# A change to a kernel

A Trainium2 kernel in raw Bass. Each change is traced through the code before it is run; then its result is given, and at the end why.

## The inputs

From the reference program:

~~~python
kernel_name = 'mk_macaron_d2_jaxref_r8_82a42d'
~~~

The reference program's inputs, by name, type and shape:

~~~text
L0_attn_x: float32 [8, 1024, 128]
L0_attn_Wq: float32 [128, 128]
L0_attn_Wk: float32 [128, 128]
L0_attn_Wv: float32 [128, 128]
L0_attn_Wo: float32 [128, 128]
L0_ffn_router_w: float32 [8, 128]
L0_ffn_lora_down: float32 [8, 16, 128]
L0_ffn_lora_up: float32 [8, 128, 16]
L1_attn_W_DQ: float32 [128, 32]
L1_attn_b_DQ: float32 [32]
L1_attn_W_UQ: float32 [32, 1024]
L1_attn_b_UQ: float32 [1024]
L1_attn_W_DKV: float32 [128, 32]
L1_attn_b_DKV: float32 [32]
L1_attn_W_UK: float32 [32, 1024]
L1_attn_b_UK: float32 [1024]
L1_attn_W_UV: float32 [32, 1024]
L1_attn_b_UV: float32 [1024]
L1_attn_W_QR: float32 [32, 256]
L1_attn_b_QR: float32 [256]
L1_attn_W_KR: float32 [128, 32]
L1_attn_b_KR: float32 [32]
L1_attn_W_O: float32 [1024, 128]
L1_attn_b_O: float32 [128]
L1_ffn_weight: float32 [128, 128]
L1_ffn_bias: float32 [128]
~~~

## The kernel

This version passes the check below. Parts that the changes do not touch are left out, as marked.

~~~python
import itertools
from contextlib import ExitStack
import numpy as np
import concourse.bass as bass
from concourse import mybir
F32 = mybir.dt.float32
F32R = mybir.dt.float32r
BF16 = mybir.dt.bfloat16
F8 = mybir.dt.float8e4
I32 = mybir.dt.int32
ALU = mybir.AluOpType
ACT = mybir.ActivationFunctionType
AX_X = mybir.AxisListType.X
P = 128
B, T, C = 8, 1024, 128
NT = T // P
HALF = T // 2
# ... lines 18 to 20 left out
H0, D0 = 16, 8
NB = T // W
HB = NB // 2
REP = 4
QUADS = H0 // 4
# ... lines 26 to 33 left out
NH, DK, DC, DR = 8, 128, 32, 32
KR = DC + DR
QR = 3 * DC
QUARTER = T // 4
# ... lines 38 to 41 left out
    def up(self, key):
        self.n += 1
        self.value[key] = self.n
        return self.sem, 1
    def at(self, key):
        return self.sem, self.value.get(key, 1)
# ... lines 48 to 55 left out
        self.engine, self.seen = engine, {}
    def wait_ge(self, sem, value):
        if self.seen.get(sem.name, 0) < value:
            self.seen[sem.name] = value
            self.engine.wait_ge(sem, value)
# ... lines 61 to 86 left out
NORM_PLACES = 16
# ... lines 88 to 98 left out
def y_at(stage, b):
    return NORMS.index((stage, b)) % 2
# ... lines 101 to 113 left out
        before = had.get(j)
# ... lines 115 to 117 left out
        kind, hb, _ = item
# ... lines 119 to 129 left out
        hb, m = divmod(n, HB)
        after, m = divmod(n + 10, HB)
# ... lines 132 to 158 left out
Q_BUFS, P_BUFS = 3, 8
def low_rank_plan():
# ... lines 161 to 168 left out
        before = had.get(j)
# ... lines 170 to 186 left out
    while g < NT * U + 26 or running or waiting:
# ... lines 188 to 195 left out
        if r == (12 if b < B else 7) and 1 <= b <= B:
            waiting[0:0] = [("proj", b - 1, i) for i in range(2)]
# ... lines 198 to 217 left out
def build_program(nc, x_in, w128, w_mla, w_out_window, w33, w1, consts, out):
    ctx = ExitStack()
    with ctx:
        def sb(name, shape, dt, where=ctx):
            return where.enter_context(nc.sbuf_tensor(name, shape, dt))
        def new_sem(name):
            return ctx.enter_context(nc.semaphore(name))
        counts = []
        def signal(name):
            counts.append(Count(new_sem(name)))
            return counts[-1]
        pair = [ctx.enter_context(nc.psum_tensor(f"pair{i}", [P, 1024], F32)) for i in range(4)]
        def bank(j):
            return pair[j // 2][:, (j % 2) * 512:(j % 2) * 512 + 512]
# ... lines 232 to 239 left out
        mv = sb("mv", [P, NORM_PLACES, NT, 2], F32)
        veps = sb("veps", [P, NORM_PLACES, NT], F32)
        rstd = sb("rstd", [P, NORM_PLACES, NT], F32)
# ... lines 243 to 269 left out
        at = [0]
# ... lines 271 to 291 left out
        once = sb("once", [P, 2, 2, HALF], F32R, win)
        rows_mem = nc.dram_tensor("rows_mem", (2, 4, REP, D0, QUADS, HALF), F32, kind="Internal").ap()
# ... lines 294 to 302 left out
        Wm = sb("Wm", list(w_mla.shape), F32)
        at[0] = 0
# ... lines 305 to 315 left out
        w_out = sb("w_out", [P, 2, C], F32, low)
# ... lines 317 to 330 left out
        prob1 = sb("prob1", [P, P_BUFS, 1024], F32, low)
        c_tq, c_xd = (prob1[:, i:i + 2, :].rearrange("p k (b n) -> p k b n", n=QB) for i in (0, 2))
        c_xdT = prob1[:, 4:6, :]
        first_y_m = prob1[:, 6, :].rearrange("p (t c) -> p t c", c=C)
# ... lines 335 to 337 left out
        o_inv = sb("o_inv", [P, 2, QUARTER], F32, low)
        o_norm = sb("o_norm", [P, 2, QUARTER], F32, low)
        o_allT = yT[:, 4:8, :].rearrange("p b c -> p (b c)")[:, 0:2 * 2 * T].rearrange(
            "p (k g q) -> p k g q", k=2, g=2)
        w_raw = yT[0:QR + 2, 2:4, :].rearrange("p b c -> p (b c)")[:, 0:NH * (KR + 1)].rearrange(
            "p (h i) -> p h i", h=NH)
        key_sum = w_mix[:, :, :].rearrange("p b c -> p (b c)"), Wm[:, 0:T]
        d_tile, d_turned = yT[:, 2, 0:T].rearrange("p (b k) -> p b k", k=QB), yT[:, 3, 0:T]
        d_q8, d_amax = sb("d_q8", [P, nb, QB], F8, low), sb("d_amax", [P, nb], F32, low)
        d_scale, d_rscale = sb("d_scale", [P, nb], F32, low), sb("d_rscale", [P, nb], F32, low)
        low.close()
        K_BANKS, PVB, ROW_BANKS = (0, 1, 2), 3, (4, 5, 6)
        S_BANKS, T_BANKS, MX_BANK, O_BANK = (0, 1), (2, 3), 4, 5
        const_landed = new_sem("const_landed"), 16
        weights_landed = new_sem("weights_landed"), 64
        q_moved = new_sem("even_queries_moved"), new_sem("odd_queries_moved")
        k_moved = new_sem("even_keys_moved"), new_sem("odd_keys_moved")
        bounced = new_sem("query_rows_in_memory"), new_sem("key_rows_in_memory")
        last_rows_stored = new_sem("last_rows_in_memory"), 16 * 8
        mx_moved = new_sem("even_maxima_moved"), new_sem("odd_maxima_moved")
        mla_landed = new_sem("mla_weights_landed"), 16
        x_landed = [(new_sem(f"x{b}_landed"), 16) for b in range(B)]
        s_out = new_sem("out_stored")
        set_dve, set_pool = signal("setup_by_dve"), signal("setup_by_pool")
        stats_done, mv_done, rstd_done = signal("norm_stats"), signal("norm_mv"), signal("norm_rstd")
        mean_done = signal("norm_mean_negated")
        y_dve, y_act = signal("norm_y_by_dve"), signal("norm_y_by_act")
# ... lines 365 to 371 left out
        def y_ready(e, stage, b):
            e.wait_ge(*y_act.at((stage, b)))
            if stage == "c":
                e.wait_ge(*y_dve.at((stage, b)))
# ... lines 376 to 394 left out
        def y_free(stage, b):
            before = y_before(stage, b)
            if before is None:
                return None
            if before[0] in "cd":
                return scaled.at(before)
            return turned.at((*before, 1))
        def norm_scale(e, stage, b, first, last):
            k = norm_at(stage, b)
            e.wait_ge(*rstd_done.at((stage, b)))
            e.wait_ge(*y_free(stage, b))
# ... lines 406 to 408 left out
            ins.then_inc(*y_dve.up((stage, b)))
        def norm_pool(e, stage, b, offset=False):
            k = norm_at(stage, b)
            e.wait_ge(*mv_done.at((stage, b)))
            e.tensor_scalar(veps[:, k, :], mv[:, k, :, 1], LN_EPS, None, ALU.add).then_inc(*mean_done.up((stage, b, 0)))
            e.wait_ge(*mean_done.at((stage, b, 0)))
            e.tensor_tensor(rstd[:, k, :], veps[:, k, :], halfneg[:, :], ALU.pow).then_inc(*rstd_done.up((stage, b)))
            if offset:
                e.tensor_scalar(mean_neg[:, k, :], mv[:, k, :, 0], -1.0, None, ALU.mult).then_inc(
                    *mean_done.up((stage, b, 1)))
                e.wait_ge(*mean_done.at((stage, b, 1)))
                e.wait_ge(*rstd_done.at((stage, b)))
                e.tensor_tensor(mean_neg[:, k, :], mean_neg[:, k, :], rstd[:, k, :], ALU.mult).then_inc(
# ... lines 422 to 424 left out
        def norm_scale_act(e, stage, b, first, last):
            k = norm_at(stage, b)
            if first == 0:
                e.wait_ge(*mean_done.at((stage, b, 2)))
                if y_free(stage, b):
                    e.wait_ge(*y_free(stage, b))
# ... lines 431 to 439 left out
        first_landed = new_sem("first_rows_of_a"), new_sem("first_rows_of_b")
# ... lines 441 to 463 left out
        def pe_first_turn(e, L):
# ... lines 465 to 467 left out
            e.matmul(bank(4)[:, 0:B], first_y[:, :], eye[0:B, 0:B], start=True, stop=True,
                     skip_group_check=True).then_inc(*first_turned.up(L))
        def pe_logits(e, L):
            e.wait_ge(*weights_landed)
            e.wait_ge(*gate_steps.at((L, "yT")))
            e.matmul(bank(4)[0:B, P:P + E], first_yT[:, :], router, start=True, stop=True,
                     skip_group_check=True).then_inc(*logits_done.up(L))
        def pe_spread_gates(e, L):
            e.wait_ge(*gate_steps.at((L, "wide")))
            e.matmul(gate_bank(L), g_wide[:, :, :].rearrange("b e r -> b (e r)"), eye[0:B, 0:B],
                     start=True, stop=True, skip_group_check=True).then_inc(*spread_gates.up(L))
# ... lines 479 to 482 left out
        def pe_mix_weights(e, L, first=0, last=B):
            if L == "b":
                e.wait_ge(*exps.at(2 * PAIRS - 1))
            for b in range(first, last):
                e.wait_ge(*up_done.at((L, b)))
                e.matmul(weight_bank(L, b // 4)[:, (b % 4) * C:(b % 4 + 1) * C], lora_down, up_gated[:, b % 2, :],
                         start=True, stop=True, skip_group_check=True).then_inc(*mixed.up((L, b)))
# ... lines 490 to 537 left out
        def pool_first_rstd(e, L):
            e.wait_ge(*gate_steps.at((L, "mv")))
# ... lines 540 to 553 left out
        def dve_first_statistics(e, L):
# ... lines 555 to 557 left out
            e.bn_aggr(first_mv[:, :], first_stats[:, :]).then_inc(*gate_steps.up((L, "mv")))
# ... lines 559 to 561 left out
        def dve_first_y(e, L):
            e.wait_ge(*first_inverse.at((L, 1)))
            e.tensor_scalar(first_y[:, :], first_rows[:, :], first_mv[:, 0:1], first_rstd[:, 1:2], ALU.subtract,
                            ALU.mult).then_inc(*gate_steps.up((L, "y")))
# ... lines 566 to 568 left out
        def dve_choose_experts(e, L):
# ... lines 570 to 574 left out
            e.scalar_tensor_tensor(out=eq1, in0=logit, scalar=top[:, 0:1], in1=expert_rank,
                                   op0=ALU.is_equal, op1=ALU.mult).then_inc(*gate_steps.up((L, "eq1")))
# ... lines 577 to 586 left out
            e.tensor_tensor(d_, top2[:, 0:1], top[:, 0:1], ALU.subtract).then_inc(*gate_steps.up((L, "d")))
            e.scalar_tensor_tensor(out=eq2, in0=rest, scalar=top2[:, 0:1], in1=expert_rank,
                                   op0=ALU.is_equal, op1=ALU.mult).then_inc(*gate_steps.up((L, "eq2")))
# ... lines 590 to 593 left out
        def dve_weigh_experts(e, L):
# ... lines 595 to 599 left out
            e.tensor_tensor(g2, g1, e_, ALU.mult).then_inc(*gate_steps.up((L, "g2")))
            e.tensor_scalar(ga, sel1, g1, None, ALU.mult).then_inc(*gate_steps.up((L, "ga")))
# ... lines 602 to 616 left out
        def dve_up_gated(e, L, first, last):
            for b in range(first, last):
                if b >= 2:
                    e.wait_ge(*mixed.at((L, b - 2)))
                e.tensor_scalar(up_gated[:, b % 2, :], lora_up, gate_col[:, b:b + 1], None,
                                ALU.mult).then_inc(*up_done.up((L, b)))
# ... lines 623 to 676 left out
        def pe_window_part(e, item, j, before):
# ... lines 678 to 685 left out
            elif kind == "once":
                e.wait_ge(*featured.at(("w", b, 1)))
                e.matmul(bank(j), w_qk[i], yT[:, b % 2, W + half * HALF:W + (half + 1) * HALF], start=True,
                         stop=True, skip_group_check=True).then_inc(*part_pe.up(item))
            elif kind == "v":
                for t in range(4):
                    c0 = W + half * HALF + t * P
                    ins = e.matmul(bank(j)[:, t * P:(t + 1) * P], yT[:, b % 2, c0:c0 + P], wv, start=True, stop=True,
                                   skip_group_check=True)
# ... lines 695 to 701 left out
            else:
                e.wait_ge(*part_act.at(("out", 2 * hb + 1, 0)))
                for t in range(4):
                    ins = e.matmul(bank(j)[:, t * C:(t + 1) * C],
                                   oT[:, t // 2, t % 2 * 2:t % 2 * 2 + 2, :].rearrange("p m w -> p (m w)"), Wo[:, :],
                                   start=True, stop=True, skip_group_check=True)
                ins.then_inc(*part_pe.up(item))
        def act_window_part(e, item, j):
            kind, hb, i = item
            b, half = divmod(hb, 2)
            if kind == "turn":
                e.wait_ge(*turned.at(("w", hb, i)))
                e.activation(yT[:, hb % 2, W + i * HALF:W + (i + 1) * HALF], bank(j), ACT.Copy).then_inc(
                    *featured.up(("w", hb, i)))
                return
            e.wait_ge(*part_pe.at(item))
            if kind == "once":
                if hb:
                    e.wait_ge(bounced[i], 128 * hb)
                e.activation(once[:, i, 0, :], bank(j), ACT.Copy, scale=(SCALE0, 1.0)[i]).then_inc(*part_act.up(item))
            elif kind == "v":
                if hb >= 2:
                    e.wait_ge(*weighed.at(HB * (hb - 1) // 2 - 1))
                tiles = bank(j).rearrange("p (t g v) -> p t g v", t=4, g=G)
                e.activation(vals[:, hb % 2, 1::2, :, 0:2 * D0], tiles, ACT.Copy)
                e.activation(vals[W:P, hb % 2, 0::2, :, 0:2 * D0], tiles[0:W], ACT.Copy)
                ins = e.activation(vals[0:W, hb % 2, 2::2, :, 0:2 * D0], tiles[W:P, 0:3], ACT.Copy)
                if half == 0:
                    if hb:
                        e.wait_ge(*weighed.at(HB * (hb - 1) // 2))
                    ins = e.activation(vals[0:W, 1, 0, :, 0:2 * D0], tiles[W:P, 3], ACT.Copy)
                ins.then_inc(*part_act.up(item))
            elif kind == "out":
                if hb >= 2:
                    e.wait_ge(*part_pe.at(("proj", hb // 2 - 1, 0)))
# ... lines 737 to 742 left out
        def dve_window_part(e, item, j):
            kind, hb, i = item
            if kind == "once":
                e.wait_ge(*part_act.at(item))
                e.scalar_tensor_tensor(out=once[:, i, 1, :], in0=bank(j), scalar=(SCALE0, 1.0)[i],
                                       in1=once[:, i, 0, :], op0=ALU.mult, op1=ALU.subtract).then_inc(
                    *part_dve.up(item))
            elif kind == "proj":
# ... lines 751 to 758 left out
        def moved(hb, i):
            return (q_moved, k_moved)[i][hb % 2], (16 * 4, 16)[i] * (hb // 2 + 1)
        def sync_spread(e, hb, i):
            if hb:
                e.wait_ge(*moved(hb - 1, i))
            e.wait_ge(*part_act.at(("once", hb, i)))
            e.wait_ge(*part_dve.at(("once", hb, i)))
            for h in range(4):
                rows = slice(h * REP * D0, (h + 1) * REP * D0)
                into = rows_mem[i, h].rearrange(("(x y) d q c -> y (d q) x c", "(x y) d q c -> x (d q) y c")[i], x=2)
                e.dma_start(into[0], once[rows, i].bitcast(F32)).then_inc(bounced[i], 16)
                e.dma_start(into[1, :, 0], once[rows, i, 0].bitcast(F32)).then_inc(bounced[i], 16)
        def sync_gather(e, hb, i):
            b, half = divmod(hb, 2)
            e.wait_ge(*last_rows_stored)
            if i == 0:
                if hb < QUERY_BUFS:
                    e.wait_ge(*set_pool.at(("slots", hb)))
                else:
                    e.wait_ge(*key_rows.at(2 * HB * (hb - QUERY_BUFS + 1) - 1))
            elif b >= 2:
                e.wait_ge(*key_rows.at(2 * HB * (2 * (b - 2) + 2) - 1))
            e.wait_ge(bounced[i], 128 * (hb + 1))
            if i:
                e.dma_start(keys[:, b % 2, :, W + half * HALF:W + (half + 1) * HALF].bitcast(F32),
                            rows_mem[1].rearrange("h p d q c -> (h p d) q c")).then_inc(k_moved[hb % 2], 16)
                return
            for h in range(4):
                e.dma_start(queries[h * REP * D0:(h + 1) * REP * D0, hb % QUERY_BUFS, :, :, h % 2, :].bitcast(F32).rearrange(
                    "p q n w -> p (q n) w"),
                    rows_mem[0, h].rearrange("p d q (n w) -> (p d) (q n) w", w=W)).then_inc(q_moved[hb % 2], 16)
        def sync_last_rows(e):
            e.wait_ge(*set_pool.at("last rows"))
            for i in range(2):
                for h in range(4):
                    e.dma_start(rows_mem[i, h, REP - 1].rearrange("d q c -> (d q) c"),
# ... lines 795 to 843 left out
        def pe_window_key_rows(e, n):
# ... lines 845 to 855 left out
            for r in range(2):
                rows = slice(64 * r, 64 * r + 64)
                e.matmul(key_row_bank(n, r).rearrange("p (q k) -> p q k", q=QUADS),
                         mask_bf[rows, 1 if half == m == 0 else 0, :],
                         both_rows[rows, :].unsqueeze(1).broadcast_to([W, QUADS, P]), start=True, stop=False,
                         skip_group_check=True)
            for q in range(QUADS):
                for r in range(2):
                    rows = slice(64 * r, 64 * r + 64)
# ... lines 865 to 890 left out
        def pe_window_scores(e, n):
# ... lines 892 to 899 left out
            for r in range(2):
                rows = slice(64 * r, 64 * r + 64)
# ... lines 902 to 904 left out
            for q in range(QUADS):
                for r in range(2):
                    rows = slice(64 * r, 64 * r + 64)
                    ins = e.matmul(bank(S_BANKS[r])[:, q * P:(q + 1) * P],
                                   queries[rows, hb % QUERY_BUFS, q, m].rearrange("p s w -> p (s w)"),
                                   keys[rows, b % 2, q, k0:k0 + 2 * W], start=False, stop=True,
                                   skip_group_check=True)
# ... lines 912 to 947 left out
        def act_window_exponentials(e, u):
# ... lines 949 to 951 left out
            e.activation(pT[:, u % P_TURNED].rearrange("p q k -> p (q k)"), key_row_bank(*divmod(u, 2)), ACT.Exp).then_inc(
# ... lines 953 to 1001 left out
        def dve_divide(e, k):
            whole = bank(O_BANK).rearrange("p (u q v) -> p u q v", u=4, q=QUADS)
            into = o_n[:, k // 2 % 2, k % 2 * 2:k % 2 * 2 + 2].rearrange("p m (r q) d -> p (m r) q d", r=2)
# ... lines 1005 to 1011 left out
            for a in range(2):
                rows = slice(64 * a, 64 * a + 64)
# ... lines 1014 to 1055 left out
        def pool_dequantise(e, key, q8, scale, dst, n_rows):
            e.wait_ge(*rounded.at(key))
            e.tensor_tensor(dst, q8, scale.unsqueeze(2).broadcast_to([P, n_rows, QB]), ALU.mult).then_inc(
# ... lines 1059 to 1068 left out
        def dve_c_result(e, b):
            for half in range(2):
# ... lines 1071 to 1073 left out
                e.scalar_tensor_tensor(out=xs, in0=c_bank(b, half).rearrange("p (t c) -> p t c", c=C), scalar=0.5,
                                       in1=xs, op0=ALU.mult, op1=ALU.add).then_inc(*x_dve.up(("c", b, half)))
# ... lines 1076 to 1111 left out
        def pe_c_product(e, b):
            if b == 0:
                e.wait_ge(*c_bias_done.at("low"))
                e.wait_ge(*mla_built.at("bo"))
            for half in range(2):
# ... lines 1117 to 1121 left out
                e.matmul(c_bank(b, half).rearrange("p (t c) -> p t c", c=C), ones_two[:, :],
                         bias_parts[:, :].unsqueeze(1).broadcast_to([2, NT // 2, C]), start=True, stop=False,
                         skip_group_check=True)
# ... lines 1125 to 1130 left out
        def dve_c_weights(e):
# ... lines 1132 to 1135 left out
            e.scalar_tensor_tensor(out=bias_parts[:, :], in0=bias_high[:, :].bitcast(F32), scalar=neg_second[0:2],
                                   in1=Wt1[:, 0:C], op0=ALU.mult, op1=ALU.add).then_inc(*c_bias_done.up("low"))
# ... lines 1138 to 1215 left out
        def pool_layers(e):
            for i in range(B + 1):
# ... lines 1218 to 1228 left out
                elif i == 5:
                    e.wait_ge(*dequant.at(("c", i - 2)))
                    e.memset(cq[QR:QR + 2, :, :].bitcast(F32), 1.0).then_inc(*set_low.up("query rows"))
                    e.wait_ge(*set_low.at("query rows"))
# ... lines 1233 to 1248 left out
        total = B * NH * NT
        set_low, mla_built = signal("low_rank_constants"), signal("low_rank_weights")
# ... lines 1251 to 1256 left out
        row_scored, row_maxed, row_topped = signal("row_scores"), signal("row_half_maxima"), signal("row_maxima")
        shift_steps = signal("shift_steps")
        shift_moved = [(new_sem(f"shift_row_{k}_first_half"), new_sem(f"shift_row_{k}_last_half")) for k in range(Q_BUFS)]
        def shift_ready(u, i):
            return shift_moved[u % Q_BUFS][i], 64 * (u // Q_BUFS + 1)
        key_scored, key_exp, pv_done = signal("key_scores"), signal("key_exponentials"), signal("weighed_values")
        summed_keys = signal("key_tiles_summed")
        half_added = signal("half_bias_added")
        totalled = signal("totals")
        o_inverse, o_ready = signal("weighed_inverse"), signal("weighed_normalised")
        o_moved, projected = (new_sem("even_heads_moved"), new_sem("odd_heads_moved")), signal("heads_projected")
        def low_bank_free(e, before):
            if before is None:
                e.wait_ge(*featured.at(("b", B - 1, 1)))
                e.wait_ge(*x_dve.at(("b", B - 1)))
                return
            kind, a, i = before
            if kind == "query":
# ... lines 1275 to 1285 left out
            else:
                e.wait_ge(*x_dve.at(("m" if kind == "proj" else "d", a, i)))
# ... lines 1288 to 1327 left out
        def final_half(half):
            return slice(4 * half, 4 * half + 4), slice(half * nb // 2, (half + 1) * nb // 2)
        def dve_final(e, part, half):
# ... lines 1331 to 1333 left out
            if part == 0:
                e.wait_ge(*x_dve.at(("m", b, half)))
                y_ready(e, *norm_before("d", b))
                for t in range(4 * half, 4 * half + 4):
                    ins = e.bn_stats(stats[:, k, t, :], x[:, b * NT + t, :])
                ins.then_inc(*stats_done.up(key))
                e.wait_ge(*stats_done.at(key))
                for t in range(4 * half, 4 * half + 4):
                    ins = e.bn_aggr(mv[:, k, t, :], stats[:, k, t, :])
                ins.then_inc(*mv_done.up(key))
            elif part == 3:
                e.wait_ge(*y_act.at(key))
                e.wait_ge(*dequant.at(("d", b - 1)))
                e.tensor_reduce(d_amax[:, cols], y[:, y_at("d", b), ts, :].rearrange("p t (b k) -> p (t b) k", k=QB),
                                AX_X, ALU.max, apply_absolute_value=True).then_inc(*q_steps.up((key, "amax")))
                e.wait_ge(*q_steps.at((key, "amax")))
                e.tensor_scalar(d_scale[:, cols], d_amax[:, cols], FP6_UNIT / 7.5, FP6_UNIT * 1e-30, ALU.mult,
                                ALU.max).then_inc(*q_steps.up((key, "scale")))
                e.wait_ge(*q_steps.at((key, "scale")))
                e.reciprocal(d_rscale[:, cols], d_scale[:, cols]).then_inc(*q_steps.up((key, "recip")))
        def pool_final(e, part, half):
# ... lines 1355 to 1357 left out
            if part == 1:
                e.wait_ge(*mv_done.at(key))
                e.tensor_scalar(veps[:, k, ts], mv[:, k, ts, 1], LN_EPS, None, ALU.add).then_inc(
                    *mean_done.up((key, 0)))
                e.wait_ge(*mean_done.at((key, 0)))
                e.tensor_tensor(rstd[:, k, ts], veps[:, k, ts], halfneg[:, ts], ALU.pow).then_inc(*rstd_done.up(key))
                e.tensor_scalar(mean_neg[:, k, ts], mv[:, k, ts, 0], -1.0, None, ALU.mult).then_inc(
                    *mean_done.up((key, 1)))
                e.wait_ge(*mean_done.at((key, 1)))
                e.wait_ge(*rstd_done.at(key))
                e.tensor_tensor(mean_neg[:, k, ts], mean_neg[:, k, ts], rstd[:, k, ts], ALU.mult).then_inc(
                    *mean_done.up((key, 2)))
            elif part == 4:
                e.wait_ge(*xd_turned.at(("d", b - 1, 1)))
                pool_scale(e, key, y[:, y_at("d", b), ts].rearrange("p t (b k) -> p (t b) k", k=QB), nb // 2,
# ... lines 1373 to 1379 left out
        def act_final(e, part, half):
            b, k = B - 1, norm_at("d", B - 1)
            ts, cols = final_half(half)
            key = "d", b, half
            if part == 2:
                e.wait_ge(*mean_done.at((key, 2)))
                e.wait_ge(*y_free("d", b))
                for t in range(4 * half, 4 * half + 4):
                    ins = e.activation(y[:, y_at("d", b), t, :], x[:, b * NT + t, :], ACT.Identity,
                                       bias=mean_neg[:, k, t:t + 1], scale=rstd[:, k, t:t + 1])
                ins.then_inc(*y_act.up(key))
            elif part == 5:
                act_round(e, key, d_tile[:, cols, :], d_q8[:, cols, :])
        def pe_low_part(e, item, j, before, part):
            kind, a, i = item
            sl = slice(i * HALF, (i + 1) * HALF)
            if part > 1 or kind in ("norm", "bias", "quantise", "final"):
                return
            low_bank_free(e, before)
            if kind == "query":
                b, h = divmod(a, NH)
                e.wait_ge(*cq_ready.at((b, 1)))
                e.matmul(bank(j), w_query[:, h, :], cq[:, b % 2, sl], start=True, stop=True,
                         skip_group_check=True).then_inc(*query_done.up((a, i)))
            elif kind == "proj":
                if a == B - 1:
                    e.wait_ge(*row_maxed.at((total - 1, 1)))
                for moved in o_moved:
                    e.wait_ge(moved, 64 * NH // 2 * (a + 1))
                for t in range(4):
                    for g in range(2):
                        ins = e.matmul(bank(j)[:, t * C:(t + 1) * C], o_allT[:, a % 2, g, (4 * i + t) * P:(4 * i + t + 1) * P], w_out[:, g, :],
                                       start=g == 0, stop=g == 1, skip_group_check=True)
                ins.then_inc(*projected.up((a, i)))
# ... lines 1414 to 1432 left out
            elif kind == "low":
                e.wait_ge(*featured.at(("m", a, 1)))
                e.matmul(bank(j), w_low, yT[:, a % 2, W + i * HALF:W + (i + 1) * HALF], start=True, stop=True,
                         skip_group_check=True).then_inc(*low_done.up((a, i)))
            elif kind == "const":
                e.wait_ge(*set_low.at("ones"))
                e.wait_ge(*cq_ready.at((a, 1)))
                for t in range(NT):
                    ins = e.matmul(bank(j)[:, t * NH:(t + 1) * NH], cq[:, a % 2, t * P:(t + 1) * P], w_const[:, :],
                                   start=True, stop=True, skip_group_check=True)
                ins.then_inc(*const_done.up(a))
            else:
                e.wait_ge(*mla_built.at("both"))
                e.wait_ge(*keys_done.at((a, 1)))
                for t in range(NT):
                    ins = e.matmul(bank(j)[:, t * DC:(t + 1) * DC], key_hl[:, a % 2, t * P:(t + 1) * P], both_parts[:, :],
                                   start=True, stop=True, skip_group_check=True)
                ins.then_inc(*value_done.up(a))
        def queries_free(e, u):
            if u >= Q_BUFS:
                e.wait_ge(*key_scored.at((NT * (u - Q_BUFS) + NT - 1, 1)))
        def act_low_part(e, item, j, before, part):
            kind, a, i = item
            sl = slice(i * HALF, (i + 1) * HALF)
            if kind == "query" and part == 2:
# ... lines 1458 to 1487 left out
        def dve_low_part(e, item, j, before, part):
# ... lines 1489 to 1495 left out
            elif kind == "product" and part == 2:
# ... lines 1497 to 1499 left out
                e.scalar_tensor_tensor(out=xs, in0=bank(j).rearrange("p (t c) -> p t c", c=C), scalar=0.5, in1=xs,
                                       op0=ALU.mult, op1=ALU.add).then_inc(*x_dve.up(("d", a, i)))
# ... lines 1502 to 1507 left out
            elif kind == "query" and part == 3:
                e.wait_ge(*q_hi_done.at((a, i)))
                queries_free(e, a)
                e.tensor_tensor(q_low[0:KR, a % Q_BUFS, sl], bank(j)[0:KR, :], q_hi[0:KR, a % Q_BUFS, sl],
                                ALU.subtract).then_inc(*q_lo_done.up((a, i)))
            elif kind == "proj" and part == 2:
                xs = x[:, a * NT + 4 * i:a * NT + 4 * i + 4, :]
                e.wait_ge(*projected.at((a, i)))
# ... lines 1516 to 1519 left out
            elif kind == "low" and part == 3:
                e.wait_ge(*low_high_done.at((a, i)))
                e.scalar_tensor_tensor(out=cq[KR:QR, k, sl], in0=bank(j)[KR:QR, :], scalar=b_dq[DC:KR],
                                       in1=cq[DC:KR, k, sl].bitcast(F32), op0=ALU.add, op1=ALU.subtract).then_inc(
                    *cq_ready.up((a, i)))
                e.scalar_tensor_tensor(out=key_hl[KR:P, k, sl], in0=bank(j)[0:KR, :], scalar=b_low[0:KR],
                                       in1=key_hl[0:KR, k, sl].bitcast(F32), op0=ALU.add, op1=ALU.subtract).then_inc(
# ... lines 1527 to 1539 left out
        def pool_low_part(e, item, j, before, part):
# ... lines 1541 to 1547 left out
            elif kind == "bias":
                xs = x[:, a * NT:(a + 1) * NT, :]
                y_ready(e, "m", a)
                e.wait_ge(*mla_built.at("bo"))
# ... lines 1552 to 1562 left out
        def row_bank_free(e, use):
            if row_place[use] >= 3:
                kind, a, i = row_uses[row_place[use] - 3]
                e.wait_ge(*(row_maxed.at((a, i)) if kind == "row" else o_inverse.at(a)))
        def pe_row_scores(e, r, i):
# ... lines 1568 to 1573 left out
            e.matmul(row_bank(("row", r, i)), q_hi[:, k, t * P:(t + 1) * P], key_hl[:, b % 2, i * HALF:(i + 1) * HALF],
                     start=True, stop=True, skip_group_check=True).then_inc(*row_scored.up((r, i)))
# ... lines 1576 to 1580 left out
            e.tensor_reduce(amax1[:, u % 2, t, i:i + 1], row_bank(("row", r, i)), AX_X, ALU.max).then_inc(
                *row_maxed.up((r, i)))
        def dve_row_top(e, u, i):
            ts4 = slice(4 * i, 4 * i + 4)
            e.wait_ge(*row_maxed.at((NT * u + 4 * i + 3, 1)))
# ... lines 1586 to 1589 left out
        def pool_shift(e, u, i):
# ... lines 1591 to 1602 left out
            e.tensor_tensor(shift_cols[:, i, :], c, mc, ALU.subtract).then_inc(*shift_steps.up((u, i, 2)))
# ... lines 1604 to 1610 left out
        def pe_key_scores(e, g, half):
# ... lines 1612 to 1618 left out
            if n >= 3:
                e.wait_ge(*key_exp.at(divmod(n - 3, 2)))
# ... lines 1621 to 1624 left out
            e.matmul(bank(j), key_h1[:, b % 2, ks], q_low[:, k, sl], start=False, stop=True,
                     skip_group_check=True).then_inc(*key_scored.up((g, half)))
        def act_exponentials(e, g):
            for half in range(2):
                e.wait_ge(*key_scored.at((g, half)))
                if half == 0 and g >= P_BUFS:
                    before = g - P_BUFS
                    e.wait_ge(*pv_done.at(before // 4))
                    if before % NT < NT - 1:
                        e.wait_ge(*summed_keys.at(max(before % NT, 1) + before // NT * NT))
                e.activation(prob1[:, g % P_BUFS, half * HALF:(half + 1) * HALF], bank(K_BANKS[(2 * g + half) % 3]),
                             ACT.Exp, scale=SCALE1).then_inc(*key_exp.up((g, half)))
        def pool_sum(e, g):
            u, t = divmod(g, NT)
            into, p = key_sum[u % 2], prob1[:, g % P_BUFS, :]
            e.wait_ge(*key_exp.at((g, 1)))
            if t == 1:
                if u >= 2:
                    e.wait_ge(*pv_done.at(2 * (u - 2) + 1))
                e.tensor_tensor(into, prob1[:, (g - 1) % P_BUFS, :], p, ALU.add).then_inc(*summed_keys.up(g))
            else:
                e.wait_ge(*summed_keys.at(g - 1))
                e.tensor_tensor(into, into, p, ALU.add).then_inc(*summed_keys.up(g))
        def pe_weigh(e, n):
            u = n // 2
            b = u // NH
            if n % 2 == 0:
                if u:
                    e.wait_ge(*o_ready.at(u - 1))
                e.wait_ge(*value_ready.at(b))
            e.wait_ge(*key_exp.at((4 * n + 3, 1)))
            if n % 2 == 1:
                if u < B * NH - 1:
                    e.wait_ge(*summed_keys.at(NT * u + 6))
                    parts = prob1[:, (NT * u + 7) % P_BUFS, :], key_sum[u % 2]
                else:
                    parts = [prob1[:, t, :] for t in range(NT)]
                row_bank_free(e, ("total", u, 0))
                for n_part, part in enumerate(parts):
                    for q in range(4):
                        done = e.matmul(row_bank(("total", u, 0))[q * DC:(q + 1) * DC, 0:QUARTER], ones_col[:, :],
                                       part[:, q * QUARTER:(q + 1) * QUARTER], start=n_part == 0,
                                       stop=n_part == len(parts) - 1, skip_group_check=True)
                done.then_inc(*totalled.up(u))
            for g in range(4 * n, 4 * n + 4):
                t = g % NT
                for q in range(4):
                    ins = e.matmul(bank(PVB)[q * DC:(q + 1) * DC, 0:QUARTER], values[:, b % 2, t, :],
                                   prob1[:, g % P_BUFS, q * QUARTER:(q + 1) * QUARTER], start=t == 0,
                                   stop=t == NT - 1, skip_group_check=True)
            ins.then_inc(*pv_done.up(n))
        def dve_invert_totals(e, u):
            e.wait_ge(*totalled.at(u))
            if u >= 2:
                e.wait_ge(*o_ready.at(u - 2))
            e.reciprocal(o_inv[:, u % 2, :], row_bank(("total", u, 0))[:, 0:QUARTER]).then_inc(*o_inverse.up(u))
        def dve_normalise(e, u):
            e.wait_ge(*o_inverse.at(u))
            e.wait_ge(*pv_done.at(2 * u + 1))
            if u >= 2:
                e.wait_ge(o_moved[u % 2], 64 * (u // 2))
            e.tensor_tensor(o_norm[:, u % 2, :], bank(PVB)[:, 0:QUARTER], o_inv[:, u % 2, :], ALU.mult).then_inc(
                *o_ready.up(u))
        def sync_move_head(e, u):
            b, h = divmod(u, NH)
            rows = slice(h % 4 * DC, (h % 4 + 1) * DC)
            if h == 0 and b >= 2:
                e.wait_ge(*projected.at((b - 2, 1)))
            e.wait_ge(*o_ready.at(u))
            for q in range(4):
                e.dma_start(o_allT[rows, b % 2, h // 4, q * QUARTER:(q + 1) * QUARTER],
                            o_norm[q * DC:(q + 1) * DC, u % 2, :]).then_inc(o_moved[u % 2], 16)
        def pe_low_weights(e, part):
            ab, out_b = bank(W_BANKS[0]), bank(W_BANKS[1])
            if part == 0:
                e.wait_ge(*mla_landed)
                e.wait_ge(*x_dve.at(("w", B - 1)))
                for h in range(NH):
                    ins = e.matmul(ab[0:QR + 2, h * (DC + 1):(h + 1) * (DC + 1)], w_uq[:, h, :], w_uk[:, h, :],
                                   start=True, stop=True, skip_group_check=True)
                ins.then_inc(*mla_product.up("query"))
            elif part == 1:
                for h in range(NH):
                    g, r = divmod(h, 4)
                    ins = e.matmul(out_b[r * DC:(r + 1) * DC, g * C:(g + 1) * C], w_uv[:, h, 0:DC], w_o[:, h, :],
                                   start=True, stop=True, skip_group_check=True)
                for h in range(NH):
                    ins = e.matmul(out_b[0:1, 2 * C:3 * C], w_uv[:, h, DC:DC + 1], w_o[:, h, :], start=h == 0,
                                   stop=h == NH - 1, skip_group_check=True)
                ins.then_inc(*mla_product.up("bias"))
            else:
                e.wait_ge(*mla_built.at("row"))
                e.matmul(out_b[:, 3 * C:4 * C], ones_row[:, :], bo_row[:, :], start=True, stop=True,
                         skip_group_check=True)
                e.matmul(ab[:, 3 * C:4 * C], ones_row[:, :], b_ffn, start=True, stop=True,
                         skip_group_check=True).then_inc(*mla_product.up("bo"))
# ... lines 1721 to 1752 left out
        def dve_low_weights(e, part):
            ab, out_b = bank(W_BANKS[0]), bank(W_BANKS[1])
            abh = ab[0:QR + 2, 0:NH * (DC + 1)].rearrange("p (h i) -> p h i", h=NH)
            if part == 0:
# ... lines 1757 to 1759 left out
                e.tensor_copy(w_raw[:, :, KR], abh[:, :, DC]).then_inc(*mla_built.up("raw"))
                e.wait_ge(*mla_built.at("raw"))
                e.tensor_copy(w_high[:, :, :], w_raw[:, :, :]).then_inc(*mla_built.up("high"))
                e.wait_ge(*mla_built.at("high"))
# ... lines 1764 to 1767 left out
                e.scalar_tensor_tensor(out=w_const[:, :], in0=w_high[:, :, KR].bitcast(F32),
                                       scalar=neg_weight[0:QR + 2], in1=w_raw[:, :, KR], op0=ALU.mult,
                                       op1=ALU.add).then_inc(*mla_built.up("const"))
            elif part == 1:
                e.wait_ge(*mla_product.at("bias"))
                e.tensor_tensor(both_parts[:, :], eye[:, 0:DC], eye[:, KR:KR + DC], ALU.add).then_inc(
                    *mla_built.up("both"))
                e.tensor_copy(w_out[:, :, :], out_b[:, 0:2 * C].rearrange("p (g c) -> p g c", g=2)).then_inc(
                    *mla_built.up("out"))
                e.tensor_tensor(bo_row[:, :], out_b[0:1, 2 * C:3 * C], b_o, ALU.add).then_inc(*mla_built.up("row"))
            else:
                e.wait_ge(*mla_product.at("bo"))
                e.tensor_scalar(half_bias[:, :], ab[:, 3 * C:4 * C], 0.5, None, ALU.mult)
                e.tensor_copy(bo_all[:, :], out_b[:, 3 * C:4 * C]).then_inc(*mla_built.up("bo"))
        def dve_low_rank(e):
            for g, early, late in plan_m:
# ... lines 1784 to 1794 left out
                if 0 <= g + ROW_LEAD < total:
                    for half in range(2):
                        dve_row_max(e, g + ROW_LEAD, half)
                    if (g + ROW_LEAD) % 4 == 3:
                        dve_row_top(e, *divmod((g + ROW_LEAD) // 4, 2))
                if t == 0 and 0 <= u < B * NH:
                    dve_invert_totals(e, u)
        def pool_low_rank(e):
            for g, early, late in plan_m:
                for (item, j, before), part in early:
                    pool_low_part(e, item, j, before, part)
                r = g + ROW_LEAD
                if r % 4 == 0 and 0 <= r - 4 < total:
                    pool_shift(e, *divmod((r - 4) // 4, 2))
                if (g - 1) % NT in range(1, 7) and 0 <= g - 1 < total - NT:
                    pool_sum(e, g - 1)
        def pe(e):
            e.wait_ge(*set_pool.at("pad"))
            pe_gated(e, "a")
            pe_window(e)
            pe_layers(e)
            pe_low_rank(e)
# ... lines 1817 to 1845 left out
        def sync(e):
# ... lines 1847 to 1866 left out
            e.wait_ge(*x_dve.at(("w", B - 1)))
            e.wait_ge(*weighed.at(units // 4 - 1))
            e.dma_start(Wm[:, :], w_mla).then_inc(mla_landed[0], 16)
            for u in range(B * NH + 2):
                if u < B * NH:
                    for i in range(2):
                        sync_move_shift(e, u, i)
                if u >= 2:
                    sync_move_head(e, u - 2)
                b, h = divmod(u, NH)
                if h == 3 and 2 <= b < B:
                    sync_store(e, b - 2)
            sync_store(e, B - 2)
            for half in range(2):
                e.wait_ge(*x_dve.at(("d", B - 1, half)))
                ts = slice(half * NT // 2, (half + 1) * NT // 2)
                e.dma_start(outr[:, B - 1, ts], x[:, (B - 1) * NT + half * NT // 2:(B - 1) * NT + (half + 1) * NT // 2, :]
# ... lines 1884 to 1906 left out
def shape_constants():
    i, j = np.arange(P)[:, None] % W, np.arange(2 * W)[None, :]
    allowed = (j > i) & (j <= i + W)
    rows = np.arange(P)
# ... lines 1911 to 1925 left out
        return np.concatenate(parts, axis=-1)
# ... lines 1927 to 1958 left out
~~~

## The check

Each version is built for the chip and then run in the instruction-level simulator with its race detector on. The run must end, and the outputs must be finite and agree with the reference within bounds. A version can fail by a data race, a semaphore race, a deadlock, NaN or inf, wrong values, a read of memory that it has not written, or a refusal by the build. The simulator fills memory that was never written with NaN and refuses most reads of bytes that still belong to an earlier tile.

## Change 1, to the kernel above

~~~diff
--- before.py
+++ after.py
@@ -345,6 +345,7 @@
         d_tile, d_turned = yT[:, 2, 0:T].rearrange("p (b k) -> p b k", k=QB), yT[:, 3, 0:T]
         d_q8, d_amax = sb("d_q8", [P, nb, QB], F8, low), sb("d_amax", [P, nb], F32, low)
         d_scale, d_rscale = sb("d_scale", [P, nb], F32, low), sb("d_rscale", [P, nb], F32, low)
+        w_last = Wm[:, T:T + C]
         low.close()
         K_BANKS, PVB, ROW_BANKS = (0, 1, 2), 3, (4, 5, 6)
         S_BANKS, T_BANKS, MX_BANK, O_BANK = (0, 1), (2, 3), 4, 5
@@ -1265,6 +1266,7 @@
         totalled = signal("totals")
         o_inverse, o_ready = signal("weighed_inverse"), signal("weighed_normalised")
         o_moved, projected = (new_sem("even_heads_moved"), new_sem("odd_heads_moved")), signal("heads_projected")
+        last_weights = new_sem("last_head_weights_moved"), 16 * 4
         def low_bank_free(e, before):
             if before is None:
                 e.wait_ge(*featured.at(("b", B - 1, 1)))
@@ -1341,8 +1343,16 @@
                 for t in range(4 * half, 4 * half + 4):
                     ins = e.bn_aggr(mv[:, k, t, :], stats[:, k, t, :])
                 ins.then_inc(*mv_done.up(key))
+            elif part == 2:
+                e.wait_ge(*rstd_done.at(key))
+                e.wait_ge(*y_free("d", b))
+                for t in range(4 * half + 2, 4 * half + 4):
+                    ins = e.tensor_scalar(y[:, y_at("d", b), t, :], x[:, b * NT + t, :], mv[:, k, t, 0:1],
+                                          rstd[:, k, t:t + 1], ALU.subtract, ALU.mult)
+                ins.then_inc(*y_dve.up(key))
             elif part == 3:
                 e.wait_ge(*y_act.at(key))
+                e.wait_ge(*y_dve.at(key))
                 e.wait_ge(*dequant.at(("d", b - 1)))
                 e.tensor_reduce(d_amax[:, cols], y[:, y_at("d", b), ts, :].rearrange("p t (b k) -> p (t b) k", k=QB),
                                 AX_X, ALU.max, apply_absolute_value=True).then_inc(*q_steps.up((key, "amax")))
@@ -1384,7 +1394,7 @@
             if part == 2:
                 e.wait_ge(*mean_done.at((key, 2)))
                 e.wait_ge(*y_free("d", b))
-                for t in range(4 * half, 4 * half + 4):
+                for t in range(4 * half, 4 * half + 2):
                     ins = e.activation(y[:, y_at("d", b), t, :], x[:, b * NT + t, :], ACT.Identity,
                                        bias=mean_neg[:, k, t:t + 1], scale=rstd[:, k, t:t + 1])
                 ins.then_inc(*y_act.up(key))
@@ -1401,9 +1411,9 @@
                 e.wait_ge(*cq_ready.at((b, 1)))
                 e.matmul(bank(j), w_query[:, h, :], cq[:, b % 2, sl], start=True, stop=True,
                          skip_group_check=True).then_inc(*query_done.up((a, i)))
+            elif kind == "proj" and a == B - 1:
+                pe_last_proj(e, i, j)
             elif kind == "proj":
-                if a == B - 1:
-                    e.wait_ge(*row_maxed.at((total - 1, 1)))
                 for moved in o_moved:
                     e.wait_ge(moved, 64 * NH // 2 * (a + 1))
                 for t in range(4):
@@ -1448,6 +1458,25 @@
                     ins = e.matmul(bank(j)[:, t * DC:(t + 1) * DC], key_hl[:, a % 2, t * P:(t + 1) * P], both_parts[:, :],
                                    start=True, stop=True, skip_group_check=True)
                 ins.then_inc(*value_done.up(a))
+        def pe_last_proj(e, i, j):
+            a, u = B - 1, B * NH - 1
+            e.wait_ge(*row_maxed.at((total - 1, 1)))
+            for k, heads in ((0, NH // 2), (1, NH // 2 - 1)):
+                e.wait_ge(o_moved[k], 64 * (NH // 2 * a + heads))
+            e.wait_ge(*last_weights)
+            for t in range(4):
+                for g in range(2):
+                    rows = slice(0, (P, P - DC)[g])
+                    e.matmul(bank(j)[:, t * C:(t + 1) * C],
+                             o_allT[rows, a % 2, g, (4 * i + t) * P:(4 * i + t + 1) * P], w_out[rows, g, :],
+                             start=g == 0, stop=False, skip_group_check=True)
+            e.wait_ge(*o_ready.at(u))
+            for t in range(4):
+                q, half = divmod(4 * i + t, QUARTER // P)
+                rows = slice(q * DC, (q + 1) * DC)
+                ins = e.matmul(bank(j)[:, t * C:(t + 1) * C], o_norm[rows, u % 2, half * P:(half + 1) * P],
+                               w_last[rows, :], start=False, stop=True, skip_group_check=True)
+            ins.then_inc(*projected.up((a, i)))
         def queries_free(e, u):
             if u >= Q_BUFS:
                 e.wait_ge(*key_scored.at((NT * (u - Q_BUFS) + NT - 1, 1)))
@@ -1654,11 +1683,9 @@
                 e.wait_ge(*value_ready.at(b))
             e.wait_ge(*key_exp.at((4 * n + 3, 1)))
             if n % 2 == 1:
-                if u < B * NH - 1:
-                    e.wait_ge(*summed_keys.at(NT * u + 6))
-                    parts = prob1[:, (NT * u + 7) % P_BUFS, :], key_sum[u % 2]
-                else:
-                    parts = [prob1[:, t, :] for t in range(NT)]
+                summed = 7 if u < B * NH - 1 else 4
+                e.wait_ge(*summed_keys.at(NT * u + summed - 1))
+                parts = [prob1[:, t, :] for t in range(summed, NT)] + [key_sum[u % 2]]
                 row_bank_free(e, ("total", u, 0))
                 for n_part, part in enumerate(parts):
                     for q in range(4):
@@ -1694,6 +1721,10 @@
             for q in range(4):
                 e.dma_start(o_allT[rows, b % 2, h // 4, q * QUARTER:(q + 1) * QUARTER],
                             o_norm[q * DC:(q + 1) * DC, u % 2, :]).then_inc(o_moved[u % 2], 16)
+        def sync_move_last_weights(e):
+            e.wait_ge(*mla_built.at("out"))
+            for q in range(4):
+                e.dma_start(w_last[q * DC:(q + 1) * DC, :], w_out[P - DC:P, 1, :]).then_inc(last_weights[0], 16)
         def pe_low_weights(e, part):
             ab, out_b = bank(W_BANKS[0]), bank(W_BANKS[1])
             if part == 0:
@@ -1806,7 +1837,7 @@
                 r = g + ROW_LEAD
                 if r % 4 == 0 and 0 <= r - 4 < total:
                     pool_shift(e, *divmod((r - 4) // 4, 2))
-                if (g - 1) % NT in range(1, 7) and 0 <= g - 1 < total - NT:
+                if (g - 1) % NT in range(1, 7) and 0 <= g - 1 < total - NT // 2:
                     pool_sum(e, g - 1)
         def pe(e):
             e.wait_ge(*set_pool.at("pad"))
@@ -1871,9 +1902,11 @@
                 if u < B * NH:
                     for i in range(2):
                         sync_move_shift(e, u, i)
-                if u >= 2:
+                if 2 <= u < B * NH + 1:
                     sync_move_head(e, u - 2)
                 b, h = divmod(u, NH)
+                if u == NH:
+                    sync_move_last_weights(e)
                 if h == 3 and 2 <= b < B:
                     sync_store(e, b - 2)
             sync_store(e, B - 2)
~~~

### Trace

1. Hunks in order.
- `w_last = Wm[:, T:T + C]`: a new name for columns 1024..1151 of `Wm`, beside `key_sum[1] = Wm[:, 0:T]`.
- `last_weights`: a new semaphore with target 64.
- `dve_final` gains part 2. It writes y for two of every four tiles, waits on `rstd_done` and `y_free`, and raises `y_dve`. Part 3 waits on `y_dve`.
- `act_final` part 2 shrinks to the first two tiles.
- `pe_low_part` sends the last "proj" to `pe_last_proj`. That function touches `bank(j)`, `o_allT`, `w_out`, `o_norm`, `w_last`, `row_maxed`, `o_moved`, `last_weights`, `o_ready` and `projected`.
- `pe_weigh`: the last unit uses `key_sum` for tiles 0..3 and `prob1` for 4..7. `pool_low_rank` widens to `total - NT // 2`.
- `sync_move_last_weights`: four DMAs at u == 8. `sync_move_head` stops at u - 2 = 62.

2. The norm split. For half 0, ACT writes t = 0, 1 and DVE writes t = 2, 3. For half 1 they write 4, 5 and 6, 7, so nothing is written twice and nothing is left out. DVE reads `mv`, which it wrote itself. Pool waited on `mv_done` before making `rstd`, and DVE waits on `rstd_done.at(key)`. The slot is guarded by `y_free("d", b)`, as on ACT. The amax read waits on both `y_act.at(key)` and `y_dve.at(key)`. Pool's scaling comes after the amax chain as far as printed. The call that passes part 2 to `dve_final` is left out. The arithmetic (x - mean)·rstd equals ACT's scale and bias form.

3. The sums. total = 8·8·8 = 512. The last unit is u = 63, g = 504..511. The new Pool condition is g - 1 < 508 with t in 1..6, so t = 1, 2, 3 run. The sum at t = 1 takes tiles 0 and 1, then 2 and 3 are added. PE waits on `summed_keys.at(504 + 3)` and uses `prob1` tiles 4..7 plus the sum, so all eight are counted once. For u = 0, `summed` is 7, which gives tile 7 plus the sum and the wait at 6, as before. Is `key_sum[1]` free at u = 63? Pool waits on `pv_done.at(2 * 61 + 1)`, and the matmuls that read the u = 61 sum are issued before the one that raises it. MATMULs complete in program order, so it is free. No exponential after g = 511 overwrites `prob1`.

4. `w_last`. The DMA waits on `mla_built.at("out")`, which DVE raises after `mla_product.at("bias")`, so the PE products that read `Wm` are done. Could `b_o` or `b_ffn` lie in those columns and be read later? Their places are left out. The DMA also sits at u = 8 on SP, behind `sync_move_shift(e, 8, ...)`, far after the weights were built. Its source, `w_out[P - DC:P, 1, :]`, is written by the copy that raises "out". Four DMAs at 16 each give 64, the full target. Partition rows 32q..32q+31 each receive the rows of head 7. The full width of `Wm` is not printed. The views `w_uq` and `w_o` suggest it is well over 1152 columns.

5. The move counts. `sync_move_head` runs for heads u = 0..62. Even heads number 32, so 64·(28 + 4) = 2048 is met. Odd heads number 31, so 64·(28 + 3) = 1984 is met. `dve_normalise(63)` waits for 64·31, which is also met. In group 1, rows 0..95 of `o_allT` are heads 4, 5 and 6, and `rows = slice(0, P - DC)` leaves out the unmoved head 7. There is no stale read and no deadlock here.

6. The head 7 operands. For i = 0, t = 0..3 gives (q, half) = (0,0), (0,1), (1,0), (1,1). For i = 1, q runs 2, 2, 3, 3. `o_norm` rows 32q and `w_last` rows 32q start on the same partition, and K = 32 for both. Tokens q·256 + half·128 match 128·(4i + t). `o_ready.at(63)` orders the read after DVE's write. The operands and indices are correct.

7. The accumulation flags in `pe_last_proj`. `bank(j)` is 512 fp32 columns, exactly one 2 KiB bank, and each t takes 128 of them. The issue order of the first loop is:
- t = 0: g0 with `start=True`, g1 with `start=False`, `stop=False`.
- t = 1: g0 with `start=True`, then g1. The same follows for t = 2 and t = 3.

The removed form finished each t before the next one started. Does it matter that four groups are now open at once? The Trainium skill's PSUM page says that a matmul with `first_mm` clears the written bits over the whole 2 KiB bank on the quadrants it writes, while leaving the data. Each output covers all 128 partitions, so all four quadrants are cleared.

8. Following the bits. After t = 0, bits 0..127 are set. The start at t = 1 clears the bank and sets 128..255. The start at t = 2 clears those and sets 256..383. The start at t = 3 clears again and sets 384..511. When the second loop begins, only columns 384..511 carry the bit. The head 7 matmul for t = 0 has `start=False` and finds the bits clear, so it overwrites columns 0..127. The partial sum of heads 0..6 is lost. The same happens at t = 1 and t = 2, and only t = 3 adds. The bank then holds head 7 alone for three of every four token tiles of batch 7, in both halves. `skip_group_check=True` silences the group check.

9. A neighbouring risk in the second loop. Matmuls with K = 32 at partitions 0 and 32 (then 64 and 96) go into one bank with no wait between them. The PSUM page warns that different row tiles may not write one bank at the same time. Elsewhere the code gives `r` halves separate banks (`S_BANKS[r]`). Both writers are on PE, so whether the race detector pairs them is uncertain. This remains possible, not certain.

10. Weighing. The norm split, the sums, the DMA counts and `w_last` close on printed waits. The cleared bits are certain on every schedule. Every value stays finite, and x for batch 7 loses seven of eight heads at tiles 0..2 and 4..6 before the last feed-forward stage, which should exceed the bounds. The row-tile conflict ranks second. The forecast is a run that ends with wrong values.

Verdict before the run: it gives wrong values (chance of passing: 4 in 100).

### Result

The version failed with a data race.

~~~text
PsumBankConflict: PSUM bank conflict (core 0): PE WRITE(pair3) and the earlier PE WRITE(pair3) both use PSUM bank 7, partitions 0-31, and nothing orders them: the earlier instruction is PE instruction #10807 and engine PE is only synchronized with PE instructions through #10797. PSUM collision: two Tensor Engine matmuls from different row tiles (stationary operands at SBUF partitions 0 and 32, tiling mode 32x128) write the same PSUM bank quadrant (partitions 0-127 and 0-127) without ordering. The PE array runs different row tiles of one tiling mode concurrently; on trn2 this is NRT error 1004 (PSUM_COLLISION) at 4 or more fp32 columns per matmul and silently wrong sums at 1-2 columns.
Prior Instruction I-16079 :  PE Matmult out=[dt.float32@pair3_set+640:[[1024, 128], [1, 128]]] in=[dt.float32@Wm_set+1024:[[2336, 32], [1, 128]], dt.float32@o_norm_set+384:[[512, 32], [1, 128]]] start_tensor_calc=False stop_tensor_calc=True tile_size=(32, 128) tile_position=(0, 0) 
Current Instruction I-16080 :  PE Matmult out=[dt.float32@pair3_set+768:[[1024, 128], [1, 128]]] in=[dt.float32@Wm_set+75776:[[2336, 32], [1, 128]], dt.float32@o_norm_set+16640:[[512, 32], [1, 128]]] start_tensor_calc=False stop_tensor_calc=True tile_size=(32, 128) tile_position=(32, 0) 
~~~

## Trying a fix

Step 9 found this. I-16079 (column 640, `t == 1`, row tile 0) and I-16080 (column 768, `t == 2`, row tile 32) share bank 7. A repair must order the tiles; steps 7 and 8 also require a single clearing `start` per bank.

~~~diff
--- before.py
+++ after.py
@@ -1470,11 +1470,15 @@
                     e.matmul(bank(j)[:, t * C:(t + 1) * C],
                              o_allT[rows, a % 2, g, (4 * i + t) * P:(4 * i + t + 1) * P], w_out[rows, g, :],
-                             start=g == 0, stop=False, skip_group_check=True)
+                             start=t == 0 and g == 0, stop=False, skip_group_check=True)
             e.wait_ge(*o_ready.at(u))
             for t in range(4):
+                if t == 2:
+                    e.wait_ge(*projected.at((a, i, "first rows")))
                 q, half = divmod(4 * i + t, QUARTER // P)
                 rows = slice(q * DC, (q + 1) * DC)
                 ins = e.matmul(bank(j)[:, t * C:(t + 1) * C], o_norm[rows, u % 2, half * P:(half + 1) * P],
                                w_last[rows, :], start=False, stop=True, skip_group_check=True)
+                if t == 1:
+                    ins.then_inc(*projected.up((a, i, "first rows")))
             ins.then_inc(*projected.up((a, i)))
         def queries_free(e, u):
~~~

The row tile changes only between `t == 1` and `t == 2`, in both halves, so one completion wait covers each change. With one clearing start, later columns first overwrite and then accumulate, and head 7 adds everywhere. The extra `projected` counts sit before the keys that readers look up with `at`. A left-out reader with a fixed count, a missing dispatch of `dve_final` part 2 or live data under `w_last` remains the risk. Chance of passing: 85 in 100.

The patched version passed the check.

The check passes, so the run confirms that both edits together work; the patched version was not run on a chip. Neither edit was tested alone. The patch cures the fault: in each half, the third and fourth head 7 matmuls now start after the first two are complete. "A repair must order the tiles" is too strong, since separate banks would also serve. Steps 7 and 8 do not "require a single clearing `start` per bank": finishing each `t` before the next start works too.

## Why change 1 failed

The Trainium skill's PSUM page gives both rules. Matmuls from different row tiles of one tiling mode must not write one bank and quadrant at once, and software has to order them; disjoint columns do not help. Before the change, every matmul of this projection used all 128 rows, so there was one row tile, and both `g` of one `t` ended before the next `start`. A chip would be harmed: 128 columns is far above the four at which the page reports error 1004. The second rule is that a start clears the written bits of the whole bank on its quadrants, so a column whose sum is still open is overwritten by the next matmul without a start.

The trace in hindsight. Step 9 found the exact place, then left it open: "whether the race detector pairs them is uncertain." Step 10 therefore ranked it second and wrongly forecast a run that ends with wrong values. The PSUM page speaks of two TensorE writes and gives a measured error at four or more columns. The second loop prints 128 columns, row starts 0 and 32, and no wait, so the conflict was as certain as the other fault. It also comes earlier: the race detector works during the run, while outputs are compared only after it.

The clearing and overwriting in steps 7 and 8 hold by the PSUM page, but the failing run stopped before any comparison, so no run showed those wrong values. The patched version mends both faults at once, and its pass does not separate them.

The counts 2048 and 1984 and the sums over tiles recount correctly.

To carry over. When a change splits a contraction into matmuls on fewer rows, check whether any two of them, in different row tiles of one tiling mode, write the same PSUM bank and quadrant with no wait between them. PE program order does not cover that pair, and the conflict is met before any output is compared.
